# A change to a kernel

A Trainium2 kernel in raw Bass. Each change is traced through the code before it is run; then its result is given, and at the end why.

## The inputs

From the reference program:

~~~python
kernel_name = 'mk_seq_preln_d1_jaxref_r8_38cda3'
_drawn_inputs = setup_inputs
def setup_inputs(seed: int=0):
    np.random.seed(seed)
    _w = jnp.asarray
    def _L0_attn_setup():
        import jax, jax.numpy as jnp
        import numpy as np
        HEADS, D_MODEL, D_V = (16, 128, 64)
        D_K = D_MODEL // HEADS
        key = jax.random.key(seed)
        k1, k2, k3, k4, k5 = jax.random.split(key, 5)
        B, T = (2, 256)
        s = 1.0 / np.sqrt(D_MODEL)
        return {'x': jax.random.normal(k1, (B, T, D_MODEL), dtype=jnp.float32), 'Wq': jax.random.normal(k2, (D_MODEL, HEADS * D_K), dtype=jnp.float32) * s, 'Wk': jax.random.normal(k3, (D_MODEL, HEADS * D_K), dtype=jnp.float32) * s, 'Wv': jax.random.normal(k4, (D_MODEL, HEADS * D_V), dtype=jnp.float32) * s, 'Wo': jax.random.normal(k5, (HEADS * D_V, D_MODEL), dtype=jnp.float32) * (1.0 / np.sqrt(HEADS * D_V))}
    _L0_attn_in = _L0_attn_setup()
    def _L0_ffn_setup():
        import jax, jax.numpy as jnp
        import numpy as np
        NUM_EXPERTS = 8
        EXPERT_CAPACITY = 2.0
        key = jax.random.key(seed)
        k1, k2, k3, k4 = jax.random.split(key, 4)
        B, T, C, H, E = (4, 512, 128, 512, NUM_EXPERTS)
        x = jax.random.normal(k1, (B, T, C), jnp.float32)
        gate_w = jax.random.normal(k2, (C, E), jnp.float32) * 0.02
        w1 = jax.random.normal(k3, (E, C, H), jnp.float32) * 0.02
        w2 = jax.random.normal(k4, (E, H, C), jnp.float32) * 0.02
        return {'x': x, 'gate_w': gate_w, 'w1': w1, 'w2': w2}
    _L0_ffn_in = _L0_ffn_setup()
    _d = {'L0_attn_x': _L0_attn_in['x'], 'L0_attn_Wq': _L0_attn_in['Wq'], 'L0_attn_Wk': _L0_attn_in['Wk'], 'L0_attn_Wv': _L0_attn_in['Wv'], 'L0_attn_Wo': _L0_attn_in['Wo'], 'L0_ffn_gate_w': _L0_ffn_in['gate_w'], 'L0_ffn_w1': _L0_ffn_in['w1'], 'L0_ffn_w2': _L0_ffn_in['w2']}
    _x0 = _d['L0_attn_x']
    _d['L0_attn_x'] = jax.random.normal(jax.random.fold_in(jax.random.key(seed), 1), (16, 256, 128), dtype=_x0.dtype)
    del _x0
    return _d
def setup_inputs(seed=0):
    import zlib
    import numpy as np
    out = dict(_drawn_inputs(seed))
    spreads = {}
    factors = {'L0_ffn_gate_w': 5.358, 'L0_ffn_w1': 4.79, 'L0_ffn_w2': 4.711}
    for name, (base, spread) in spreads.items():
        noise = np.random.default_rng([zlib.crc32(name.encode()), seed]).standard_normal(out[name].shape)
        drawn = base * np.exp(spread * noise) if base else spread * noise
        out[name] = jnp.asarray(drawn.astype(out[name].dtype))
    for name, factor in factors.items():
        out[name] = (out[name] * factor).astype(out[name].dtype)
    return out
~~~

## The kernel

This version passes the check below. Parts that the changes do not touch are left out, as marked.

~~~python
import numpy as np
import concourse.bass as bass
from concourse import mybir
from contextlib import ExitStack
F32 = mybir.dt.float32
F32R = mybir.dt.float32r
BF16 = mybir.dt.bfloat16
U32 = mybir.dt.uint32
ALU = mybir.AluOpType
ACT = mybir.ActivationFunctionType
AX = mybir.AxisListType
P = 128
B, T, D = 16, 256, 128
TB = T // P
H, DK, DV = 16, 8, 64
HG = 4
G = H // HG
ROWS = P // HG
HALF = P // 2
UNITS = B * G
E, FF = 8, 512
CAP = 2 * T // E
HC = FF // P
EPS = 1e-5
MASKED = -1e30
RING = 2
def has(index, n):
    return not isinstance(index, int) or 0 <= index < n
def await_count(engine, sem, count):
    if not isinstance(count, int) or count > 0:
        engine.wait_ge(sem, count)
def bcast(ap, axis, n):
    ap = ap.unsqueeze(axis)
    shape = list(ap.shape)
    shape[axis] = n
    return ap.broadcast_to(shape)
def f32(ap):
    return ap.bitcast(F32)
def block_kernel(nc, x, w_q, w_k, w_v, w_o, gate_w, w1, w2, out):
    x_tiles = x.rearrange("b (t p) d -> p (b t) d", p=P)
    out_tiles = out.rearrange("b (t p) d -> p (b t) d", p=P)
    with ExitStack() as ctx:
        def sb(name, shape, dt=F32, scope=ctx):
            return scope.enter_context(nc.sbuf_tensor(name, shape, dt))
        def sem(name, scope=ctx):
            return scope.enter_context(nc.semaphore(name))
        x_all = sb("x_all", [P, B * TB, D])
        xg_hi = sb("xg_hi", [P, B * TB, D], F32R)
        xg_lo = sb("xg_lo", [P, B * TB, D], F32R)
        gate_logit = sb("gate_logit", [P, B * TB, E])
        ident = sb("ident", [P, P])
        w1_raw = sb("w1_raw", [P, E, FF])
        with nc.sbuf_tensor("k_diag_even", [P, G, HG, T], F32R) as k_diag_even:
            pass
        w2_sb = sb("w2_sb", [P, E, HC, D])
        experts_loaded = sem("experts_loaded")
        attention(nc, x_tiles, w_q, w_k, w_v, w_o, gate_w, w1, w2,
                  x_all, xg_hi, xg_lo, gate_logit, ident, w1_raw, w2_sb, k_diag_even, experts_loaded)
        experts(nc, out_tiles, x_all, xg_hi, xg_lo, gate_logit, ident, w1_raw, w2_sb,
                experts_loaded)
def attention(nc, x_tiles, w_q, w_k, w_v, w_o, gate_w, w1, w2,
              x_all, xg_hi, xg_lo, gate_logit, ident, w1_raw, w2_sb, k_diag_even, experts_loaded):
    with ExitStack() as ctx:
        def sb(name, shape, dt=F32):
            return ctx.enter_context(nc.sbuf_tensor(name, shape, dt))
        def ps(name, shape):
            return ctx.enter_context(nc.psum_tensor(name, shape, F32))
        def sem(name):
            return ctx.enter_context(nc.semaphore(name))
# ... lines 70 to 95 left out
        xn2 = sb("xn2", [P, TB, D])
# ... lines 97 to 105 left out
        q_rows = nc.dram_tensor("q_rows", [H, 4, DK, T], F32).ap()
        k_rows = nc.dram_tensor("k_rows", [H, 4, DK, T], F32).ap()
# ... lines 108 to 118 left out
        XPARTS = (0, 1, 4, 8, 12, 16)
# ... lines 120 to 165 left out
        xn2_ready = sem("xn2_ready")
        x2T_done = sem("x2T_done")
        x2T_ready = sem("x2T_ready")
        xg_hi_done = sem("xg_hi_done")
        xg_lo_done = sem("xg_lo_done")
        gate_done = sem("gate_done")
        gate_ready = sem("gate_ready")
        QK_STORES = 16 * 8
        QK_LOADS = 16 * (1 + HG)
        Q_HI, Q_LO = (0, q_rows, (0, 1)), (0, q_rows, (2, 3))
        K_HI, K_LO = (1, k_rows, (0, 2)), (1, k_rows, (1, 3))
        def store_rows(engine, source, rows):
            w, to, copies = rows
            for copy in copies:
                engine.dma_start(to[:, copy, :, :], f32(source[:, w, :])).then_inc(qk_stored, 16)
        def batches(engine, batch):
            for b in range(-2, 4):
                batch(b, b % 2)
            with engine.Fori(2, (B - 2) // 2) as pair:
                for k in range(2):
                    batch(pair * 2 + k, k)
            for b in range(B - 2, B + 3):
                batch(b, b % 2)
        block = ctx.enter_context(nc.Block())
        @block.sync
        def _(sp):
            def load_x(i):
                part = slice(XPARTS[i] * TB, XPARTS[i + 1] * TB)
                sp.dma_start(x_all[:, part, :], x_tiles[:, part, :]).then_inc(x_loaded[i], 16)
            load_x(0)
            sp.dma_start(wqk_raw[:, 0, :], w_q).then_inc(wqk_loaded, 16)
            sp.dma_start(wqk_raw[:, 1, :], w_k).then_inc(wqk_loaded, 16)
            sp.dma_start(wv_raw[:, :], w_v).then_inc(wv_loaded, 16)
            load_x(1)
            sp.dma_start(wo_sb[:, :, :], w_o.rearrange("(c p) n -> p c n", p=P)).then_inc(wo_loaded, 16)
            sp.dma_start(gate_sb[:, :], gate_w).then_inc(wo_loaded, 16)
            for b in range(B):
                sp.wait_ge(qk_hi_done, b + 1)
                await_count(sp, qk_loaded, QK_LOADS * b)
                store_rows(sp, qk_hi, Q_HI)
                if b > 0:
                    store_rows(sp, qk_hi, K_HI)
                sp.wait_ge(qk_lo_done, b + 1)
                store_rows(sp, qk_lo, Q_LO)
                if b > 0:
                    store_rows(sp, qk_lo, K_LO)
                sp.wait_ge(qk_stored, QK_STORES * (b + 1))
                if b < RING:
                    sp.wait_ge(zeroed, b + 1)
                await_count(sp, s1_done, G * (b - 1))
                sp.dma_start(f32(qT[b % RING][:, :, :]),
                             q_rows.rearrange("(j i) r d t -> (i r d) j t", j=G)).then_inc(qk_loaded, 16)
                for i in range(HG):
                    sp.dma_start(f32(k_diag[b % RING][i * ROWS:(i + 1) * ROWS, :, i, :]),
                                 k_rows.rearrange("(j i) r d t -> i (r d) j t", j=G)[i]).then_inc(qk_loaded, 16)
                if b == 0:
                    for i in range(2, len(XPARTS) - 1):
                        load_x(i)
                if b == 1:
                    sp.dma_start(w1_raw[:, :, :], w1.rearrange("e c h -> c e h")).then_inc(experts_loaded, 16)
            sp.wait_ge(s1_done, G * (B - 1))
            sp.dma_start(w2_sb[:, :, :, :], w2.rearrange("e (k p) c -> p e k c", p=P)).then_inc(experts_loaded, 16)
        @block.gpsimd
        def _(pool):
            nc.gpsimd.memset(ident[:, :], 0.0).then_inc(consts, 1)
            nc.gpsimd.memset(ident_bf[:, :], 0.0).then_inc(consts, 1)
            nc.gpsimd.memset(causal[:, :], 0.0).then_inc(consts, 1)
            nc.gpsimd.memset(neg_half[:, :], -0.5)
            nc.gpsimd.memset(eps_sb[:, :], EPS).then_inc(consts, 1)
            pool.wait_ge(consts, 4)
            for m in (ident, ident_bf):
                nc.gpsimd.affine_select(out=m[:, :], in_=m[:, :], compare_op=ALU.not_equal, fill=1.0, base=0,
                                        pattern=[[-1, P]], channel_multiplier=1).then_inc(consts2, 1)
            nc.gpsimd.affine_select(out=causal[:, :], in_=causal[:, :], compare_op=ALU.is_ge, fill=MASKED,
                                    base=0, pattern=[[-1, P]], channel_multiplier=1).then_inc(consts2, 1)
            def zeros_and_masks():
                nc.gpsimd.memset(f32(k_diag[0][:, :, :, :]), 0.0).then_inc(zeroed, 1)
# ... lines 243 to 301 left out
        def _(act):
            act.wait_ge(wqk_loaded, 32)
            for w in range(2):
                nc.scalar.activation(wqk_hi[:, w, :], wqk_raw[:, w, :], ACT.Copy,
                                     scale=(DK ** -0.5 if w == 0 else 1.0)).then_inc(w_hi, 1)
            def exps(r, block_, scores, keys, first, done):
                for i in range(HG):
                    last = nc.scalar.activation(
                        prob[r][:, first + i * keys:first + (i + 1) * keys], scores[:, i, :], ACT.Exp,
                        bias=neg_max[:, r, block_, i:i + 1], accum_out=sums[:, r, block_, i:i + 1])
                last.then_inc(done, 1)
            def batch(b, par):
                for j in range(G):
                    u = b * G + j
                    r1, r2, rm = (j + 1) % RING, j % RING, (j + 1) % RING
                    if has(u + 1, UNITS):
                        act.wait_ge(max0, u + 2)
                        await_count(act, normed, u * 2)
                        exps(r1, 0, s0_ps, P, 0, exp0)
                    if j == 2 and has(b + 2, B):
                        act.wait_ge(xT_done, b + 3)
                        nc.scalar.activation(xT_hi[par][:, :], misc_ps[0][:, 0:T], ACT.Copy).then_inc(xT_hi_done, 1)
                    if j == 3 and has(b + 2, B):
                        act.wait_ge(qk_done, b + 3)
                        await_count(act, qk_stored, QK_STORES * (b + 2))
                        nc.scalar.activation(qk_hi[:, :, :], misc_ps[0][:, :].rearrange("p (a t) -> p a t", a=2),
                                             ACT.Copy).then_inc(qk_hi_done, 1)
                        if isinstance(b, int) and b == -2:
                            act.wait_ge(qk_hi_done, 1)
                            store_rows(act, qk_hi, K_HI)
                            act.wait_ge(wv_loaded, 16)
                            nc.scalar.activation(wv_hi[:, :], wv_raw[:, :], ACT.Copy).then_inc(w_hi, 1)
                            act.wait_ge(qk_lo_done, 1)
                            store_rows(act, qk_lo, K_LO)
                    if has(u - 1, UNITS):
                        act.wait_ge(t_done, (u - 1) * 3 + 1)
                        await_count(act, ctx_done, u - 2)
                        nc.scalar.activation(probT[rm][:, 0:512], t_ps[rm][:, :], ACT.Copy).then_inc(t_act, 1)
                    if has(u + 1, UNITS):
                        act.wait_ge(max1, u + 2)
                        exps(r1, 1, s1_ps, T, HG * P, exp1)
                    if has(u - 1, UNITS):
                        act.wait_ge(t_done, (u - 1) * 3 + 2)
                        nc.scalar.activation(probT[rm][:, 512:1024], t_ps[1 - rm][:, :], ACT.Copy).then_inc(t_act, 1)
                    if has(u + 2, UNITS):
                        w, q = u + 2, (j + 2) % G
                        vb = par if j < 2 else 1 - par
                        act.wait_ge(v_done, w + 1)
                        await_count(act, ctx_done, w - q - G)
                        nc.scalar.activation(v_sb[vb][:, q % 2, (q // 2) * 512:(q // 2 + 1) * 512],
                                             misc_ps[0][:, :], ACT.Copy).then_inc(v_ready, 1)
                    if j == 1 and has(b - 2, B):
                        act.wait_ge(xn2_ready, b - 1)
                        nc.scalar.activation(xg_hi[:, bass.ds((b - 2) * TB, TB), :], xn2[:, :, :],
                                             ACT.Copy).then_inc(xg_hi_done, 1)
            batches(act, batch)
        @block.vector
        def _(dve):
            def norm_stats(src, bn, mv, bn_done, bn_count, stats_done):
                nc.vector.memset(holds_wait[:, :], 0.0)
                for tb in range(TB):
                    last = nc.vector.bn_stats(bn[:, tb, :], src(tb))
                last.then_inc(bn_done, 1)
                dve.wait_ge(bn_done, bn_count)
                nc.vector.memset(holds_wait[:, :], 0.0)
                for tb in range(TB):
                    last = nc.vector.bn_aggr(mv[:, tb, :], bn[:, tb, :])
                last.then_inc(stats_done, 1)
            def norm(dst, src, mv, rstd, done):
                for tb in range(TB):
                    last = nc.vector.tensor_scalar(dst[:, tb, :], src(tb), mv[:, tb, 0:1], rstd[:, tb:tb + 1],
                                                   ALU.subtract, ALU.mult)
                last.then_inc(done, 1)
            def split_qk_weights():
                dve.wait_ge(w_hi, 2)
                nc.vector.scalar_tensor_tensor(out=wqk_lo[:, 0, :], in0=wqk_raw[:, 0, :], scalar=DK ** -0.5,
                                               in1=f32(wqk_hi[:, 0, :]), op0=ALU.mult, op1=ALU.subtract).then_inc(w_lo, 1)
                nc.vector.tensor_tensor(wqk_lo[:, 1, :], wqk_raw[:, 1, :], f32(wqk_hi[:, 1, :]),
                                        ALU.subtract).then_inc(w_lo, 1)
            def batch(b, par):
                for j in range(G):
# ... lines 383 to 415 left out
                    if j == 0 and has(b - 2, B):
                        dve.wait_ge(rstd2_done, b - 1)
                        await_count(dve, x2T_done, b - 2)
                        await_count(dve, xg_lo_done, b - 2)
                        norm(xn2, lambda tb: x_all[:, (b - 2) * TB + tb, :], mv2, rstd2, xn2_ready)
                    if j == 0 and has(b - 3, B):
                        dve.wait_ge(gate_done, b - 2)
# ... lines 423 to 428 left out
                    if j == 2 and has(b + 2, B):
                        dve.wait_ge(xT_hi_done, b + 3)
                        nc.vector.tensor_tensor(xT_lo[par][:, :], misc_ps[0][:, 0:T], f32(xT_hi[par][:, :]),
                                                ALU.subtract).then_inc(xT_ready, 1)
                    if j == 3 and has(b + 2, B):
                        dve.wait_ge(qk_hi_done, b + 3)
                        nc.vector.tensor_tensor(qk_lo[:, :, :], misc_ps[0][:, :].rearrange("p (a t) -> p a t", a=2),
                                                f32(qk_hi[:, :, :]), ALU.subtract).then_inc(qk_lo_done, 1)
                        if isinstance(b, int) and b == -2:
                            dve.wait_ge(w_hi, 3)
                            nc.vector.tensor_tensor(wv_lo[:, :], wv_raw[:, :], f32(wv_hi[:, :]), ALU.subtract).then_inc(w_lo, 1)
                    if j == 2 and has(b - 2, B):
                        dve.wait_ge(xg_hi_done, b - 1)
                        tiles = bass.ds((b - 2) * TB, TB)
                        nc.vector.tensor_tensor(xg_lo[:, tiles, :], xn2[:, :, :], f32(xg_hi[:, tiles, :]),
                                                ALU.subtract).then_inc(xg_lo_done, 1)
                    if has(u - 2, UNITS):
                        dve.wait_ge(ctx_done, u - 1)
                        await_count(dve, wo_done, u - 3)
# ... lines 448 to 463 left out
            def split_product(out_, w_h, w_l, x_h, x_l):
                nc.tensor.matmul(out_, w_h, x_h, start=True, stop=False)
                nc.tensor.matmul(out_, w_h, x_l, start=False, stop=False)
                return nc.tensor.matmul(out_, w_l, x_h, start=False, stop=True)
# ... lines 468 to 594 left out
                        nc.tensor.matmul(s0_ps[:, :, :], qT[kb][:, q, 0:P], k_diag[kb][:, q, :, 0:P], start=False, stop=True,
                                         skip_group_check=True).then_inc(s0_done, 1)
            batches(pe, batch)
def experts(nc, out_tiles, x_all, xg_hi, xg_lo, gate_logit, ident, w1_raw, w2_sb, experts_loaded):
    with ExitStack() as ctx:
        def sb(name, shape, dt=F32):
            return ctx.enter_context(nc.sbuf_tensor(name, shape, dt))
        def ps(name, shape):
            return ctx.enter_context(nc.psum_tensor(name, shape, F32))
        def sem(name):
            return ctx.enter_context(nc.semaphore(name))
        TILES = B * TB
        EP = E // 2
        QB = 4
        LB = 2
        LOADS = B // LB
        STEPS = range(-4, B + 2)
        LAST = B - QB
        w1_hi = sb("w1_hi", [P, E, FF], F32R)
        w1_lo = sb("w1_lo", [P, E, FF], F32R)
# ... lines 615 to 619 left out
        left = sb("left", [P, T])
        top8 = sb("top8", [P, CAP // 8, 8])
        top_at = sb("top_at", [P, CAP // 8, 8], U32)
        tok_row = sb("tok_row", [P, CAP], BF16)
        tok_twice = sb("tok_twice", [P, 2, CAP])
        prob_twice = sb("prob_twice", [P, 2, CAP])
        slot_tok = sb("slot_tok", [P, EP, B])
        slot_prob = sb("slot_prob", [P, EP, B])
        tok_no = sb("tok_no", [P, TB])
        col_no = sb("col_no", [P, T], BF16)
        toks = [sb(f"toks{r}", [P, LB, E * CAP], BF16) for r in range(RING)]
        pick = [sb(f"pick{r}", [P, TB, E * CAP], F32R) for r in range(RING)]
        xin_hi = [sb(f"xin_hi{r}", [P, E, QB, CAP], F32R) for r in range(RING)]
        xin_lo = [sb(f"xin_lo{r}", [P, E, QB, CAP], F32R) for r in range(RING)]
        hT = [w1_raw[:, r * EP:(r + 1) * EP, :].rearrange("p (h a) (k n) -> p h (a k) n", h=2, n=QB * CAP)
              for r in range(RING)]
        y_sb = [sb(f"y_sb{r}", [P, QB, D]) for r in range(RING)]
        y_parts = [sb(f"y_parts{r}", [P, QB, EP, 2, D], F32R) for r in range(RING)]
        place = [sb(f"place{r}", [P, EP, T], F32R) for r in range(RING)]
        tok_rows = nc.dram_tensor("tok_rows", [P, CAP], BF16).ap()
        pick_hi_ps = [ps(f"pick_hi_ps{r}", [P, E, CAP]) for r in range(RING)]
        pick_lo_ps = [ps(f"pick_lo_ps{r}", [P, E, CAP]) for r in range(RING)]
        h_ps = [ps(f"h_ps{r}", [P, 2, QB * CAP]) for r in range(RING)]
        y_ps = ps("y_ps", [P, QB, D])
        out_ps = ps("out_ps", [P, TB, 2, D])
        last_place = [part[:, :, :].rearrange("p t (a n) -> p (t a) n", a=2) for part in pick]
        last_out_ps = [to[:, :, :].rearrange("p (t a e) s -> p t a (e s)", t=TB, a=2)
                       for to in (*pick_hi_ps, *pick_lo_ps)]
        def out_ps_of(b):
            return out_ps[:, :, :, :] if b < LAST else last_out_ps[b - LAST]
        def place_of(b):
            return place[b % RING][:, :, :] if b < B - RING else last_place[b % RING]
        numbered = sem("numbered")
        route = sem("route")
        weight_done = sem("weight_done")
        probsT_done = sem("probsT_done")
        rounds = sem("rounds")
        found = sem("found")
        row_ready = sem("row_ready")
        row_stored = sem("row_stored")
        toks_loaded = [sem(f"toks_loaded{i}") for i in range(LOADS)]
        twice_ready = sem("twice_ready")
        twiceT_done = sem("twiceT_done")
        slots_ready = sem("slots_ready")
        w1_hi_done = sem("w1_hi_done")
        w1_ready = sem("w1_ready")
        pick_ready = sem("pick_ready")
        pick_done = sem("pick_done")
        xin_hi_ready = sem("xin_hi_ready")
        xin_lo_ready = sem("xin_lo_ready")
        h_done = sem("h_done")
# ... lines 671 to 680 left out
        block = ctx.enter_context(nc.Block())
        @block.sync
        def _(sp):
            sp.wait_ge(row_ready, 1)
            sp.dma_start(tok_rows, tok_row[:, :]).then_inc(row_stored, 16)
            sp.wait_ge(row_stored, 16)
            rows = tok_rows.rearrange("(b e) s -> b (e s)", e=E)
            for i in range(LOADS):
                await_count(sp, pick_ready, (i - 1) * LB)
                sp.dma_start(toks[i % RING][:, :, :],
                             bcast(rows[i * LB:(i + 1) * LB, :], 0, P)).then_inc(toks_loaded[i], 16)
            with sp.Fori(0, B) as b:
                sp.wait_ge(out_ready, b + 1)
                sp.dma_start(out_tiles[:, bass.ds(b * TB, TB), :], x_all[:, bass.ds(b * TB, TB), :]).then_inc(stored, 16)
            sp.wait_ge(stored, 16 * B)
        @block.gpsimd
        def _(pool):
            nc.gpsimd.iota(tok_no[:, :], pattern=[[P, TB]], base=0, channel_multiplier=1,
                           allow_small_or_imprecise_dtypes=True).then_inc(numbered, 1)
            nc.gpsimd.iota(col_no[:, :], pattern=[[1, T]], base=0, channel_multiplier=0,
                           allow_small_or_imprecise_dtypes=True).then_inc(numbered, 1)
            pool.wait_ge(experts_loaded, 32)
            for ep in range(EP):
                pair = slice(2 * ep, 2 * ep + 2)
                pool.wait_ge(w1_hi_done, ep + 1)
                nc.gpsimd.tensor_tensor(w1_lo[:, pair, :], w1_raw[:, pair, :], f32(w1_hi[:, pair, :]),
                                        ALU.subtract).then_inc(w1_ready, 1)
            for m in range(B):
                parts = y_parts[m // QB % RING]
                pool.wait_ge(y_hi_ready, m + 1)
                nc.gpsimd.tensor_tensor(parts[:, :, m % EP, 1, :], y_sb[m % RING][:, :, :],
                                        f32(parts[:, :, m % EP, 0, :]), ALU.subtract).then_inc(y_lo_ready, 1)
        @block.scalar
        def _(act):
            act.wait_ge(route, 2)
            nc.scalar.activation(shifted[:, :, :], shifted[:, :, :], ACT.Exp).then_inc(weight_done, 1)
            act.wait_ge(experts_loaded, 32)
            for ep in range(EP):
                pair = slice(2 * ep, 2 * ep + 2)
                nc.scalar.activation(w1_hi[:, pair, :], w1_raw[:, pair, :], ACT.Copy).then_inc(w1_hi_done, 1)
            def split_y(m):
                act.wait_ge(y_ready, m + 1)
                await_count(act, out_done, (m // QB - 1) * QB)
                nc.scalar.activation(y_parts[m // QB % RING][:, :, m % EP, 0, :], y_sb[m % RING][:, :, :],
                                     ACT.Copy).then_inc(y_hi_ready, 1)
            for n in STEPS:
                b = n + 4
                if has(b, B):
                    act.wait_ge(pick_done, b + 1)
                    await_count(act, h_done, (b // QB - 1) * 16)
                    nc.scalar.activation(xin_hi[b // QB % RING][:, :, b % QB, :], pick_hi_ps[b % RING][:, :, :],
                                         ACT.Copy).then_inc(xin_hi_ready, 1)
                m = n - 2
                if has(n, B):
                    if n < RING:
                        act.wait_ge(w1_ready, EP // RING * (n + 1))
                    await_count(act, y_done, n - 1)
                    for k in range(4):
                        if k == 2 and has(m, B):
                            split_y(m)
                        act.wait_ge(h_done, 4 * n + k + 1)
                        nc.scalar.activation(hT[n % RING][:, k // 2, 2 * (k % 2):2 * (k % 2) + 2, :],
                                             h_ps[k % 2][:, :, :], ACT.Gelu).then_inc(h_ready, 1)
                elif has(m, B):
                    split_y(m)
        @block.vector
        def _(dve):
# ... lines 748 to 764 left out
            for k in range(CAP // 8):
# ... lines 766 to 769 left out
                if k < CAP // 8 - 1:
                    dve.wait_ge(found, k + 1)
                    nc.vector.match_replace(out=left[:, :], in_to_replace=top8[:, k, :], in_values=left[:, :],
                                            imm_value=-1.0).then_inc(rounds, 1)
            dve.wait_ge(found, CAP // 8)
            at = top_at[:, :, :].rearrange("p k s -> p (k s)")
            nc.vector.tensor_copy(tok_row[:, :], at).then_inc(row_ready, 1)
            nc.vector.tensor_copy(tok_twice[:, :, :], bcast(at, 1, 2)).then_inc(twice_ready, 1)
            nc.vector.tensor_copy(prob_twice[:, :, :],
                                  bcast(top8[:, :, :].rearrange("p k s -> p (k s)"), 1, 2)).then_inc(twice_ready, 1)
            dve.wait_ge(twiceT_done, 1)
            for to, source in ((slot_tok, h_ps[1][:, 0, 0:P]), (slot_prob, h_ps[1][:, 0, P:2 * P])):
                by_pair = source.rearrange("p (b ep h) -> p h ep b", b=B, h=2)
                for half in range(2):
                    rows = slice(half * CAP, (half + 1) * CAP)
                    nc.vector.tensor_copy(to[rows, :, :], by_pair[rows, half, :, :]).then_inc(slots_ready, 1)
            dve.wait_ge(numbered, 2)
            def picks(b):
                if has(b, B):
                    if b % LB == 0:
                        dve.wait_ge(toks_loaded[b // LB], 16)
                    await_count(dve, pick_done, b - 1)
                    for tb in range(TB):
                        last = nc.vector.tensor_scalar(pick[b % RING][:, tb, :], toks[b // LB % RING][:, b % LB, :],
                                                       tok_no[:, tb:tb + 1], None, ALU.is_equal)
                    last.then_inc(pick_ready, 1)
            def placing(b):
                for ep in range(EP):
                    last = nc.vector.tensor_scalar(place_of(b)[:, ep, :], col_no[:, :],
                                                   slot_tok[:, ep, b:b + 1], None, ALU.is_equal)
                last.then_inc(place_ready, 1)
            def add_out(b):
                tiles = slice(b * TB, (b + 1) * TB)
                dve.wait_ge(out_done, b + 1)
                nc.vector.tensor_tensor(x_all[:, tiles, :], out_ps_of(b)[:, :, 0, :], x_all[:, tiles, :],
                                        ALU.add).then_inc(out_hi_added, 1)
                dve.wait_ge(out_hi_added, b + 1)
                nc.vector.tensor_tensor(x_all[:, tiles, :], out_ps_of(b)[:, :, 1, :], x_all[:, tiles, :],
                                        ALU.add).then_inc(out_ready, 1)
            picks(0)
            for n in STEPS:
                picks(n + 5)
                b = n + 4
                if has(b, B):
                    dve.wait_ge(pick_done, b + 1)
                    await_count(dve, h_done, (b // QB - 1) * 16)
                    nc.vector.tensor_copy(xin_lo[b // QB % RING][:, :, b % QB, :], pick_lo_ps[b % RING][:, :, :]).then_inc(xin_lo_ready, 1)
                b = n - 5
                if has(b, LAST):
                    add_out(b)
# ... lines 820 to 822 left out
                    placing(b)
                b = n
                if B - RING <= b < B:
                    dve.wait_ge(pick_done, B)
                    placing(b)
                m = n - 1
                if has(m, B):
                    if m == 0:
                        dve.wait_ge(slots_ready, 4)
                    dve.wait_ge(y_done, m + 1)
                    await_count(dve, y_lo_ready, m - 1)
# ... lines 834 to 839 left out
        def _(pe):
            def out_product(b, pairs):
                for tb in range(TB):
                    for ep in pairs:
                        last = nc.tensor.matmul(out_ps_of(b)[:, tb, :, :], place_of(b)[:, ep, tb * P:(tb + 1) * P],
                                                y_parts[b // QB % RING][:, b % QB, ep, :, :],
                                                start=(ep == 0 and (b < LAST or tb == 0)), stop=(ep == EP - 1),
                                                skip_group_check=b >= LAST)
                return last
# ... lines 849 to 854 left out
            nc.tensor.transpose(h_ps[1][:, 0, P:2 * P], prob_twice[:, :, :].rearrange("p h s -> p (h s)"),
                                ident[:, :]).then_inc(twiceT_done, 1)
            for n in STEPS:
                b = n + 4
                if has(b, B):
                    pe.wait_ge(pick_ready, b + 1)
                    await_count(pe, xin_hi_ready, b - 1)
                    await_count(pe, xin_lo_ready, b - 1)
                    for part, to in ((xg_hi, pick_hi_ps[b % RING]), (xg_lo, pick_lo_ps[b % RING])):
                        for tb in range(TB):
                            last = nc.tensor.matmul(to[:, :, :], part[:, b * TB + tb, :], pick[b % RING][:, tb, :],
                                                    start=(tb == 0), stop=(tb == TB - 1))
                    last.then_inc(pick_done, 1)
                if has(n, B):
                    if n == 0:
                        pe.wait_ge(slots_ready, 4)
                    if n < EP:
                        pe.wait_ge(w1_ready, n + 1)
                    quarter = n // QB
                    pe.wait_ge(xin_hi_ready, (quarter + 1) * QB)
                    pe.wait_ge(xin_lo_ready, (quarter + 1) * QB)
                    for k in range(4):
                        e = 2 * (n % EP) + k // 2
                        await_count(pe, h_ready, 4 * n + k - 1)
                        for c in range(2):
                            hidden = slice((2 * (k % 2) + c) * P, (2 * (k % 2) + c + 1) * P)
                            xh = xin_hi[quarter % RING][:, e, :, :].rearrange("p b s -> p (b s)")
                            xl = xin_lo[quarter % RING][:, e, :, :].rearrange("p b s -> p (b s)")
                            to = h_ps[k % 2][:, c, :]
                            nc.tensor.matmul(to, w1_hi[:, e, hidden], xh, start=True, stop=False)
                            nc.tensor.matmul(to, w1_hi[:, e, hidden], xl, start=False, stop=False)
                            last = nc.tensor.matmul(to, w1_lo[:, e, hidden], xh, start=False, stop=True)
                        last.then_inc(h_done, 1)
                b = n - 5
                if has(b, LAST):
                    pe.wait_ge(place_ready, b + 1)
                    pe.wait_ge(y_lo_ready, (b // QB + 1) * EP)
                    await_count(pe, out_ready, b)
                    out_product(b, range(EP)).then_inc(out_done, 1)
                m = n - 1
                if has(m, B):
# ... lines 896 to 914 left out
INPUTS = ["L0_attn_x", "L0_attn_Wq", "L0_attn_Wk", "L0_attn_Wv", "L0_attn_Wo",
          "L0_ffn_gate_w", "L0_ffn_w1", "L0_ffn_w2"]
def kernel(**inputs):
# ... lines 918 to 921 left out
    for name in INPUTS:
        a = np.ascontiguousarray(inputs[name])
        arrays[f"in_{name}"] = a
        aps.append(nc.dram_tensor(f"in_{name}", a.shape, mybir.dt.from_np(a.dtype), kind="ExternalInput").ap())
    result = nc.dram_tensor("out_0", [B, T, D], F32, kind="ExternalOutput").ap()
# ... lines 927 to 930 left out
~~~

## The check

Each version is built for the chip and then run in the instruction-level simulator with its race detector on. The run must end, and the outputs must be finite and agree with the reference within bounds. A version can fail by a data race, a semaphore race, a deadlock, NaN or inf, wrong values, a read of memory that it has not written, or a refusal by the build. The simulator fills memory that was never written with NaN and refuses most reads of bytes that still belong to an earlier tile. The race detector takes semaphore waits and drains, with what follows from them, as order. Queue order serves between TensorE's matmuls and transposes, except in the row-tile case below; on another engine it does not order a compute instruction's write after an earlier compute instruction's read, whatever the distance. It also counts as data races, when nothing orders them, two engines on one PSUM bank and 32-partition quadrant, reads included; two matmuls from different row tiles of one tiling mode into one bank and quadrant; and two Pool instructions in which different Q7 cores both read or both write the same 16 partitions, the cores being counted from each operand's start partition. A wait on an engine's compute instruction covers its earlier compute instructions. Most reads of SBUF or PSUM bytes last written under another tensor's name are refused, padding included.

## Change 1, to the kernel above

~~~diff
--- before.py
+++ after.py
@@ -45,8 +45,6 @@
         def sem(name, scope=ctx):
             return scope.enter_context(nc.semaphore(name))
         x_all = sb("x_all", [P, B * TB, D])
-        xg_hi = sb("xg_hi", [P, B * TB, D], F32R)
-        xg_lo = sb("xg_lo", [P, B * TB, D], F32R)
         gate_logit = sb("gate_logit", [P, B * TB, E])
         ident = sb("ident", [P, P])
         w1_raw = sb("w1_raw", [P, E, FF])
@@ -54,12 +52,14 @@
             pass
         w2_sb = sb("w2_sb", [P, E, HC, D])
         experts_loaded = sem("experts_loaded")
+        xn2_stored = sem("xn2_stored")
+        xn2_rows = nc.dram_tensor("xn2_rows", [B * T, D], F32).ap()
         attention(nc, x_tiles, w_q, w_k, w_v, w_o, gate_w, w1, w2,
-                  x_all, xg_hi, xg_lo, gate_logit, ident, w1_raw, w2_sb, k_diag_even, experts_loaded)
-        experts(nc, out_tiles, x_all, xg_hi, xg_lo, gate_logit, ident, w1_raw, w2_sb,
-                experts_loaded)
+                  x_all, xn2_rows, gate_logit, ident, w1_raw, w2_sb, k_diag_even, experts_loaded, xn2_stored)
+        experts(nc, out_tiles, x_all, xn2_rows, gate_logit, ident, w1_raw, w2_sb,
+                experts_loaded, xn2_stored)
 def attention(nc, x_tiles, w_q, w_k, w_v, w_o, gate_w, w1, w2,
-              x_all, xg_hi, xg_lo, gate_logit, ident, w1_raw, w2_sb, k_diag_even, experts_loaded):
+              x_all, xn2_rows, gate_logit, ident, w1_raw, w2_sb, k_diag_even, experts_loaded, xn2_stored):
     with ExitStack() as ctx:
         def sb(name, shape, dt=F32):
             return ctx.enter_context(nc.sbuf_tensor(name, shape, dt))
@@ -166,8 +166,6 @@
         xn2_ready = sem("xn2_ready")
         x2T_done = sem("x2T_done")
         x2T_ready = sem("x2T_ready")
-        xg_hi_done = sem("xg_hi_done")
-        xg_lo_done = sem("xg_lo_done")
         gate_done = sem("gate_done")
         gate_ready = sem("gate_ready")
         QK_STORES = 16 * 8
@@ -199,7 +197,13 @@
             load_x(1)
             sp.dma_start(wo_sb[:, :, :], w_o.rearrange("(c p) n -> p c n", p=P)).then_inc(wo_loaded, 16)
             sp.dma_start(gate_sb[:, :], gate_w).then_inc(wo_loaded, 16)
+            def store_tokens(b):
+                sp.wait_ge(xn2_ready, b + 1)
+                sp.dma_start(xn2_rows[b * T:(b + 1) * T, :].rearrange("(t p) d -> p t d", p=P),
+                             xn2[:, :, :]).then_inc(xn2_stored, 16)
             for b in range(B):
+                if b >= 4:
+                    store_tokens(b - 4)
                 sp.wait_ge(qk_hi_done, b + 1)
                 await_count(sp, qk_loaded, QK_LOADS * b)
                 store_rows(sp, qk_hi, Q_HI)
@@ -223,8 +227,11 @@
                         load_x(i)
                 if b == 1:
                     sp.dma_start(w1_raw[:, :, :], w1.rearrange("e c h -> c e h")).then_inc(experts_loaded, 16)
+            store_tokens(B - 4)
             sp.wait_ge(s1_done, G * (B - 1))
             sp.dma_start(w2_sb[:, :, :, :], w2.rearrange("e (k p) c -> p e k c", p=P)).then_inc(experts_loaded, 16)
+            for b in range(B - 3, B):
+                store_tokens(b)
         @block.gpsimd
         def _(pool):
             nc.gpsimd.memset(ident[:, :], 0.0).then_inc(consts, 1)
@@ -350,10 +357,6 @@
                         await_count(act, ctx_done, w - q - G)
                         nc.scalar.activation(v_sb[vb][:, q % 2, (q // 2) * 512:(q // 2 + 1) * 512],
                                              misc_ps[0][:, :], ACT.Copy).then_inc(v_ready, 1)
-                    if j == 1 and has(b - 2, B):
-                        act.wait_ge(xn2_ready, b - 1)
-                        nc.scalar.activation(xg_hi[:, bass.ds((b - 2) * TB, TB), :], xn2[:, :, :],
-                                             ACT.Copy).then_inc(xg_hi_done, 1)
             batches(act, batch)
         @block.vector
         def _(dve):
@@ -416,7 +419,7 @@
                     if j == 0 and has(b - 2, B):
                         dve.wait_ge(rstd2_done, b - 1)
                         await_count(dve, x2T_done, b - 2)
-                        await_count(dve, xg_lo_done, b - 2)
+                        await_count(dve, xn2_stored, (b - 2) * 16)
                         norm(xn2, lambda tb: x_all[:, (b - 2) * TB + tb, :], mv2, rstd2, xn2_ready)
                     if j == 0 and has(b - 3, B):
                         dve.wait_ge(gate_done, b - 2)
@@ -437,11 +440,6 @@
                         if isinstance(b, int) and b == -2:
                             dve.wait_ge(w_hi, 3)
                             nc.vector.tensor_tensor(wv_lo[:, :], wv_raw[:, :], f32(wv_hi[:, :]), ALU.subtract).then_inc(w_lo, 1)
-                    if j == 2 and has(b - 2, B):
-                        dve.wait_ge(xg_hi_done, b - 1)
-                        tiles = bass.ds((b - 2) * TB, TB)
-                        nc.vector.tensor_tensor(xg_lo[:, tiles, :], xn2[:, :, :], f32(xg_hi[:, tiles, :]),
-                                                ALU.subtract).then_inc(xg_lo_done, 1)
                     if has(u - 2, UNITS):
                         dve.wait_ge(ctx_done, u - 1)
                         await_count(dve, wo_done, u - 3)
@@ -595,7 +593,7 @@
                         nc.tensor.matmul(s0_ps[:, :, :], qT[kb][:, q, 0:P], k_diag[kb][:, q, :, 0:P], start=False, stop=True,
                                          skip_group_check=True).then_inc(s0_done, 1)
             batches(pe, batch)
-def experts(nc, out_tiles, x_all, xg_hi, xg_lo, gate_logit, ident, w1_raw, w2_sb, experts_loaded):
+def experts(nc, out_tiles, x_all, xn2_rows, gate_logit, ident, w1_raw, w2_sb, experts_loaded, xn2_stored):
     with ExitStack() as ctx:
         def sb(name, shape, dt=F32):
             return ctx.enter_context(nc.sbuf_tensor(name, shape, dt))
@@ -606,9 +604,8 @@
         TILES = B * TB
         EP = E // 2
         QB = 4
-        LB = 2
-        LOADS = B // LB
-        STEPS = range(-4, B + 2)
+        GATHERS = 3
+        STEPS = range(-1, B + 2)
         LAST = B - QB
         w1_hi = sb("w1_hi", [P, E, FF], F32R)
         w1_lo = sb("w1_lo", [P, E, FF], F32R)
@@ -620,51 +617,48 @@
         left = sb("left", [P, T])
         top8 = sb("top8", [P, CAP // 8, 8])
         top_at = sb("top_at", [P, CAP // 8, 8], U32)
-        tok_row = sb("tok_row", [P, CAP], BF16)
         tok_twice = sb("tok_twice", [P, 2, CAP])
         prob_twice = sb("prob_twice", [P, 2, CAP])
         slot_tok = sb("slot_tok", [P, EP, B])
         slot_prob = sb("slot_prob", [P, EP, B])
-        tok_no = sb("tok_no", [P, TB])
+        row_base = sb("row_base", [P, EP, B])
+        slot_row = sb("slot_row", [P, EP, B], U32)
         col_no = sb("col_no", [P, T], BF16)
-        toks = [sb(f"toks{r}", [P, LB, E * CAP], BF16) for r in range(RING)]
-        pick = [sb(f"pick{r}", [P, TB, E * CAP], F32R) for r in range(RING)]
-        xin_hi = [sb(f"xin_hi{r}", [P, E, QB, CAP], F32R) for r in range(RING)]
-        xin_lo = [sb(f"xin_lo{r}", [P, E, QB, CAP], F32R) for r in range(RING)]
+        xs = [sb(f"xs{r}", [P, QB, D]) for r in range(GATHERS)]
+        xin_hi = [sb(f"xin_hi{r}", [P, 2, QB, CAP], F32R) for r in range(RING)]
+        xin_lo = [sb(f"xin_lo{r}", [P, 2, QB, CAP], F32R) for r in range(RING)]
         hT = [w1_raw[:, r * EP:(r + 1) * EP, :].rearrange("p (h a) (k n) -> p h (a k) n", h=2, n=QB * CAP)
               for r in range(RING)]
         y_sb = [sb(f"y_sb{r}", [P, QB, D]) for r in range(RING)]
         y_parts = [sb(f"y_parts{r}", [P, QB, EP, 2, D], F32R) for r in range(RING)]
-        place = [sb(f"place{r}", [P, EP, T], F32R) for r in range(RING)]
-        tok_rows = nc.dram_tensor("tok_rows", [P, CAP], BF16).ap()
-        pick_hi_ps = [ps(f"pick_hi_ps{r}", [P, E, CAP]) for r in range(RING)]
-        pick_lo_ps = [ps(f"pick_lo_ps{r}", [P, E, CAP]) for r in range(RING)]
+        place = [sb(f"place{r}", [P, EP, T], F32R) for r in range(2 * RING)]
+        xin_ps = ps("xin_ps", [P, QB, 2 * CAP])
         h_ps = [ps(f"h_ps{r}", [P, 2, QB * CAP]) for r in range(RING)]
         y_ps = ps("y_ps", [P, QB, D])
         out_ps = ps("out_ps", [P, TB, 2, D])
-        last_place = [part[:, :, :].rearrange("p t (a n) -> p (t a) n", a=2) for part in pick]
-        last_out_ps = [to[:, :, :].rearrange("p (t a e) s -> p t a (e s)", t=TB, a=2)
-                       for to in (*pick_hi_ps, *pick_lo_ps)]
+        last_ps = [ps(f"last_ps{i}", [P, TB, 2, D]) for i in range(QB - 1)]
         def out_ps_of(b):
-            return out_ps[:, :, :, :] if b < LAST else last_out_ps[b - LAST]
+            if b < LAST:
+                return out_ps[:, :, :, :]
+            if b < B - 1:
+                return last_ps[b - LAST][:, :, :, :]
+            return xin_ps[:, :, :].rearrange("p (t a) d -> p t a d", t=TB)
         def place_of(b):
-            return place[b % RING][:, :, :] if b < B - RING else last_place[b % RING]
+            return place[b % RING if b < B - RING else b % RING + RING][:, :, :]
         numbered = sem("numbered")
         route = sem("route")
         weight_done = sem("weight_done")
         probsT_done = sem("probsT_done")
         rounds = sem("rounds")
         found = sem("found")
-        row_ready = sem("row_ready")
-        row_stored = sem("row_stored")
-        toks_loaded = [sem(f"toks_loaded{i}") for i in range(LOADS)]
+        rows_ready = sem("rows_ready")
+        gathered = [sem(f"gathered{r}") for r in range(GATHERS)]
         twice_ready = sem("twice_ready")
         twiceT_done = sem("twiceT_done")
         slots_ready = sem("slots_ready")
         w1_hi_done = sem("w1_hi_done")
         w1_ready = sem("w1_ready")
-        pick_ready = sem("pick_ready")
-        pick_done = sem("pick_done")
+        xin_done = sem("xin_done")
         xin_hi_ready = sem("xin_hi_ready")
         xin_lo_ready = sem("xin_lo_ready")
         h_done = sem("h_done")
@@ -681,21 +675,13 @@
         block = ctx.enter_context(nc.Block())
         @block.sync
         def _(sp):
-            sp.wait_ge(row_ready, 1)
-            sp.dma_start(tok_rows, tok_row[:, :]).then_inc(row_stored, 16)
-            sp.wait_ge(row_stored, 16)
-            rows = tok_rows.rearrange("(b e) s -> b (e s)", e=E)
-            for i in range(LOADS):
-                await_count(sp, pick_ready, (i - 1) * LB)
-                sp.dma_start(toks[i % RING][:, :, :],
-                             bcast(rows[i * LB:(i + 1) * LB, :], 0, P)).then_inc(toks_loaded[i], 16)
             with sp.Fori(0, B) as b:
                 sp.wait_ge(out_ready, b + 1)
                 sp.dma_start(out_tiles[:, bass.ds(b * TB, TB), :], x_all[:, bass.ds(b * TB, TB), :]).then_inc(stored, 16)
             sp.wait_ge(stored, 16 * B)
         @block.gpsimd
         def _(pool):
-            nc.gpsimd.iota(tok_no[:, :], pattern=[[P, TB]], base=0, channel_multiplier=1,
+            nc.gpsimd.iota(row_base[:, :, :], pattern=[[0, EP], [T, B]], base=0, channel_multiplier=0,
                            allow_small_or_imprecise_dtypes=True).then_inc(numbered, 1)
             nc.gpsimd.iota(col_no[:, :], pattern=[[1, T]], base=0, channel_multiplier=0,
                            allow_small_or_imprecise_dtypes=True).then_inc(numbered, 1)
@@ -705,7 +691,20 @@
                 pool.wait_ge(w1_hi_done, ep + 1)
                 nc.gpsimd.tensor_tensor(w1_lo[:, pair, :], w1_raw[:, pair, :], f32(w1_hi[:, pair, :]),
                                         ALU.subtract).then_inc(w1_ready, 1)
+            def gathers(n):
+                if has(n, B):
+                    await_count(pool, xin_done, n - GATHERS + 1)
+                    for q in range(QB):
+                        b = n // QB * QB + q
+                        nc.gpsimd.indirect_dma_start(
+                            xs[n % GATHERS][:, q, :], None, xn2_rows,
+                            bass.IndirectOffsetOnAxis(ap=slot_row[:, n % EP, b:b + 1], axis=0)).then_inc(gathered[n % GATHERS], 16)
+            pool.wait_ge(xn2_stored, 16 * B)
+            pool.wait_ge(rows_ready, 1)
+            for n in range(GATHERS - 1):
+                gathers(n)
             for m in range(B):
+                gathers(m + GATHERS - 1)
                 parts = y_parts[m // QB % RING]
                 pool.wait_ge(y_hi_ready, m + 1)
                 nc.gpsimd.tensor_tensor(parts[:, :, m % EP, 1, :], y_sb[m % RING][:, :, :],
@@ -724,11 +723,11 @@
                 nc.scalar.activation(y_parts[m // QB % RING][:, :, m % EP, 0, :], y_sb[m % RING][:, :, :],
                                      ACT.Copy).then_inc(y_hi_ready, 1)
             for n in STEPS:
-                b = n + 4
-                if has(b, B):
-                    act.wait_ge(pick_done, b + 1)
-                    await_count(act, h_done, (b // QB - 1) * 16)
-                    nc.scalar.activation(xin_hi[b // QB % RING][:, :, b % QB, :], pick_hi_ps[b % RING][:, :, :],
+                w = n + 1
+                if has(w, B):
+                    act.wait_ge(xin_done, w + 1)
+                    await_count(act, h_done, 4 * (w - 1))
+                    nc.scalar.activation(xin_hi[w % RING][:, :, :, :], xin_ps[:, :, :].rearrange("p b (h s) -> p h b s", h=2),
                                          ACT.Copy).then_inc(xin_hi_ready, 1)
                 m = n - 2
                 if has(n, B):
@@ -773,7 +772,6 @@
                                             imm_value=-1.0).then_inc(rounds, 1)
             dve.wait_ge(found, CAP // 8)
             at = top_at[:, :, :].rearrange("p k s -> p (k s)")
-            nc.vector.tensor_copy(tok_row[:, :], at).then_inc(row_ready, 1)
             nc.vector.tensor_copy(tok_twice[:, :, :], bcast(at, 1, 2)).then_inc(twice_ready, 1)
             nc.vector.tensor_copy(prob_twice[:, :, :],
                                   bcast(top8[:, :, :].rearrange("p k s -> p (k s)"), 1, 2)).then_inc(twice_ready, 1)
@@ -784,15 +782,8 @@
                     rows = slice(half * CAP, (half + 1) * CAP)
                     nc.vector.tensor_copy(to[rows, :, :], by_pair[rows, half, :, :]).then_inc(slots_ready, 1)
             dve.wait_ge(numbered, 2)
-            def picks(b):
-                if has(b, B):
-                    if b % LB == 0:
-                        dve.wait_ge(toks_loaded[b // LB], 16)
-                    await_count(dve, pick_done, b - 1)
-                    for tb in range(TB):
-                        last = nc.vector.tensor_scalar(pick[b % RING][:, tb, :], toks[b // LB % RING][:, b % LB, :],
-                                                       tok_no[:, tb:tb + 1], None, ALU.is_equal)
-                    last.then_inc(pick_ready, 1)
+            dve.wait_ge(slots_ready, 2)
+            nc.vector.tensor_tensor(slot_row[:, :, :], slot_tok[:, :, :], row_base[:, :, :], ALU.add).then_inc(rows_ready, 1)
             def placing(b):
                 for ep in range(EP):
                     last = nc.vector.tensor_scalar(place_of(b)[:, ep, :], col_no[:, :],
@@ -806,14 +797,13 @@
                 dve.wait_ge(out_hi_added, b + 1)
                 nc.vector.tensor_tensor(x_all[:, tiles, :], out_ps_of(b)[:, :, 1, :], x_all[:, tiles, :],
                                         ALU.add).then_inc(out_ready, 1)
-            picks(0)
             for n in STEPS:
-                picks(n + 5)
-                b = n + 4
-                if has(b, B):
-                    dve.wait_ge(pick_done, b + 1)
-                    await_count(dve, h_done, (b // QB - 1) * 16)
-                    nc.vector.tensor_copy(xin_lo[b // QB % RING][:, :, b % QB, :], pick_lo_ps[b % RING][:, :, :]).then_inc(xin_lo_ready, 1)
+                w = n + 1
+                if has(w, B):
+                    dve.wait_ge(xin_hi_ready, w + 1)
+                    await_count(dve, h_done, 4 * (w - 1))
+                    nc.vector.tensor_tensor(xin_lo[w % RING][:, :, :, :], xin_ps[:, :, :].rearrange("p b (h s) -> p h b s", h=2),
+                                            f32(xin_hi[w % RING][:, :, :, :]), ALU.subtract).then_inc(xin_lo_ready, 1)
                 b = n - 5
                 if has(b, LAST):
                     add_out(b)
@@ -823,7 +813,6 @@
                     placing(b)
                 b = n
                 if B - RING <= b < B:
-                    dve.wait_ge(pick_done, B)
                     placing(b)
                 m = n - 1
                 if has(m, B):
@@ -855,31 +844,27 @@
             nc.tensor.transpose(h_ps[1][:, 0, P:2 * P], prob_twice[:, :, :].rearrange("p h s -> p (h s)"),
                                 ident[:, :]).then_inc(twiceT_done, 1)
             for n in STEPS:
-                b = n + 4
-                if has(b, B):
-                    pe.wait_ge(pick_ready, b + 1)
-                    await_count(pe, xin_hi_ready, b - 1)
-                    await_count(pe, xin_lo_ready, b - 1)
-                    for part, to in ((xg_hi, pick_hi_ps[b % RING]), (xg_lo, pick_lo_ps[b % RING])):
-                        for tb in range(TB):
-                            last = nc.tensor.matmul(to[:, :, :], part[:, b * TB + tb, :], pick[b % RING][:, tb, :],
-                                                    start=(tb == 0), stop=(tb == TB - 1))
-                    last.then_inc(pick_done, 1)
+                w = n + 1
+                if has(w, B):
+                    pe.wait_ge(gathered[w % GATHERS], 16 * QB * (w // GATHERS + 1))
+                    await_count(pe, xin_lo_ready, w)
+                    for q in range(QB):
+                        last = nc.tensor.transpose(xin_ps[:, q, :], xs[w % GATHERS][:, q, :], ident[:, :])
+                    last.then_inc(xin_done, 1)
                 if has(n, B):
                     if n == 0:
                         pe.wait_ge(slots_ready, 4)
                     if n < EP:
                         pe.wait_ge(w1_ready, n + 1)
-                    quarter = n // QB
-                    pe.wait_ge(xin_hi_ready, (quarter + 1) * QB)
-                    pe.wait_ge(xin_lo_ready, (quarter + 1) * QB)
+                    pe.wait_ge(xin_hi_ready, n + 1)
+                    pe.wait_ge(xin_lo_ready, n + 1)
                     for k in range(4):
                         e = 2 * (n % EP) + k // 2
                         await_count(pe, h_ready, 4 * n + k - 1)
                         for c in range(2):
                             hidden = slice((2 * (k % 2) + c) * P, (2 * (k % 2) + c + 1) * P)
-                            xh = xin_hi[quarter % RING][:, e, :, :].rearrange("p b s -> p (b s)")
-                            xl = xin_lo[quarter % RING][:, e, :, :].rearrange("p b s -> p (b s)")
+                            xh = xin_hi[n % RING][:, k // 2, :, :].rearrange("p b s -> p (b s)")
+                            xl = xin_lo[n % RING][:, k // 2, :, :].rearrange("p b s -> p (b s)")
                             to = h_ps[k % 2][:, c, :]
                             nc.tensor.matmul(to, w1_hi[:, e, hidden], xh, start=True, stop=False)
                             nc.tensor.matmul(to, w1_hi[:, e, hidden], xl, start=False, stop=False)
~~~

### Trace

1. Hunks in order.
- Outer scope: `xg_hi`, `xg_lo` leave; semaphore `xn2_stored` and DRAM tensor `xn2_rows` [4096, 128] arrive.
- Attention, SP: `store_tokens` copies `xn2` to DRAM once per batch. ACT loses the `xg_hi` write and DVE the `xg_lo` write; DVE's `norm` now waits on `xn2_stored`.
- Experts, tensors: `tok_row`, `tok_no`, `toks`, `pick` leave; `row_base`, `slot_row`, `xs` (3 slots) arrive; `xin_*` shrink to one expert pair; `place` grows to 4.
- Experts, PSUM: `pick_*_ps` leave; `xin_ps` and three `last_ps` arrive.
- Pool issues indirect gathers, between its `y` subtractions.
- ACT and DVE split `xin_ps` at `w = n + 1`; PE transposes `xs`; STEPS begins at -1.

2. Space. The outer scope loses 2 * 32 * 128 * 4 = 32 KiB. In experts, `pick` (8 KiB), `toks` (4 KiB) and 24 KiB of `xin` go, while `xs` (6 KiB) and two more `place` (8 KiB) come, so SBUF shrinks. PSUM: `xin_ps` 4*128 fp32 is one bank, `h_ps` two, `y_ps` one, `out_ps` one, `last_ps` three: 8 banks, which fits.

3. Can the stores lock attention? DVE batch b writes token batch b-2 after `await_count(dve, xn2_stored, (b - 2) * 16)`, so stores 0..b-3 must have landed. Store b-3 opens SP iteration b+1. SP iteration b before it needs `qk_hi_done` and `qk_lo_done` at b+1, produced in batch b-2, and `s1_done` at G*(b-1), which covers units of batches up to b-2. First: DVE batch 3 writes token 1 after store 0, at the head of SP iteration 4, where `xn2_ready` 1 came in batch 2. Middle: batch 8 needs store 5, in SP iteration 9. Last: batch 17 needs store 14, after the w2 load whose wait is `s1_done` 60; store 12 stands before that wait, so token 13 can be written. Nothing printed closes a cycle here. Only one store is in flight at a time, so the shared semaphore's counts are unambiguous.

4. Does the store of token batch 15 outlive attention's `xn2`? Only Pool waits for 16 * B, in the next block. Writes by ACT or DVE to bytes laid over `xn2` before anything derived from that wait would race. Whether such a tensor lies there depends on lines 70 to 95, which are left out. This stays possible, not shown.

5. Row numbers. `row_base` has pattern [[0, EP], [T, B]], so it holds 256*b. `dve.wait_ge(numbered, 2)` orders it, and `dve.wait_ge(slots_ready, 2)` covers both halves of `slot_tok`, which the loop fills first. The sum is at most 4095, exact in fp32, written to U32. Partition half*64+s is expert 2*ep+half, slot s, and the transpose puts it at column h*64+s, agreeing with `"p b (h s) -> p h b s"` and with `xin_hi[n % RING][:, k // 2, ...]`.

6. `xin_ps` sharing. PE waits `xin_lo_ready` w before overwriting; DVE waits `xin_hi_ready` w+1, hence ACT's read is over. ACT and DVE read the bank one after the other, so no two engines meet there. Slot reuse of `xin_hi` and `xin_lo`: `h_done` at 4*(w-1) means steps 0..w-2 have finished, which are the readers of that slot.

7. Final output of b = 15 into `xin_ps`. Lines 896 to 914 are left out, but the product reads `place_of(15)`, which DVE writes at step 15, after its `xin_lo` of w = 15 at step 14. A product ordered after that placement therefore follows both reads of `xin_ps`. The removed `pick_done` wait guarded the old alias on `pick`; `place[2]` and `place[3]` have no earlier user.

8. Gather ring. `gathers(n)` waits `xin_done >= n - 2`; n = 3 overwrites `xs[0]` after `xin_done` 1, the transposes of w = 0. PE waits `gathered[w % 3] >= 64 * (w // 3 + 1)`: 64 for w = 0, 128 for w = 3. Slot and count agree; the four DMAs of one group are all awaited together.

9. Does Pool issue every gather early enough? Before the loop it issues gathers 0 and 1. Iteration m = 0: `gathers(m + GATHERS - 1)` is gathers(2), whose `xin_done` count is 0 and skipped. Then `pool.wait_ge(y_hi_ready, m + 1)` waits for 1. Gather 3 comes only in iteration m = 1, behind that wait.

10. Who raises `y_hi_ready` to 1? `split_y(0)` on ACT. ACT calls it with `m = n - 2`, so at n = 2, inside the `k == 2` branch. At n = -1, 0 and 1, m is negative, and the `elif has(m, B)` branch is for n >= 16. No earlier call exists.

11. What stands before it in ACT's step 2? With w = n + 1 = 3, `act.wait_ge(xin_done, w + 1)` waits for 4. Only PE raises `xin_done`, once per w; the fourth increment follows the transposes of w = 3, at PE step 2, behind `pe.wait_ge(gathered[0], 128)`. Gather 0 gives 64; the other 64 come from gather 3.

12. Closing the chain: gather 3 needs `y_hi_ready` 1, which needs `split_y(0)`, which needs ACT past `xin_done` 4, which needs the transposes of w = 3, which need gather 3. Each link is program order on one engine or a printed wait. Two gathers ahead of the loop are one too few for ACT's order.

13. Does an engine get that far? PE step -1 transposes w = 0, step 0 w = 1, step 1 w = 2, all from gathers 0 to 2, which Pool issues without a `y` wait. ACT step 1 handles w = 2 with `h_done` 4 from step 0, then its four activations with `w1_ready` 4, already given since Pool does all `w1_lo` work before its gathers. Step 2 is reached, and PE, ACT and Pool stop there; DVE stops too, since `xin_hi_ready` 4 never comes.

14. Ranking. The circular wait of step 12 holds on every schedule, since it rests on waits and queue order alone. The possible overlap on `xn2` in step 4 needs a layout that is not printed. Operand shapes, banks and indices showed no refusal or wrong value. The forecast is a hang in the expert block at step 2, before any output tile is stored.

Verdict before the run: it deadlocks (chance of passing: 3 in 100).

### Result

The version failed with a data race.

~~~text
RaceCondition: Single-core race (core 0)
WRITE(w1_lo) without proper synchronization with prior op READ(xn2) that updates xn2_stored to 256, but this WRITE only waited on xn2_stored >= 240. The prior op is SDMA packets on HWDGE queue of SP (qSPDynamicHW) engines 0,1,2,3,4,5,6,7,8,9,10,11,12,13,14,15 (#231 on engine 0).
Prior Instruction I-379 :  SP DMACopy wait:S[xn2_ready]>=16 out=[dt.float32@xn2_rows_set+491520:[[128, 128], [16384, 2], [1, 128]]] in=[dt.float32@xn2_set:[[256, 128], [128, 2], [1, 128]]] queue=qSPDynamicHW mode=Copy oob_is_err=True cce_op=AluOpType.bypass single_packet=False ant_dge_precooked=True  update:S[xn2_stored]+=16
Current Instruction I-4297 :  PL TensorTensor wait:S[w1_hi_done]>=2 out=[dt.float32r@w1_lo_set+1024:[[4096, 128], [1, 1024]]] in=[dt.float32@w1_raw_set+1024:[[4096, 128], [1, 1024]], dt.float32@w1_hi_set+1024:[[4096, 128], [1, 1024]]] op=AluOpType.subtract  update:S[w1_ready]++1
~~~

## Trying a fix

Step 4 left this open: I-379, SP's store of token batch 15, reads `xn2` and raises `xn2_stored` to 256, while Pool's `w1_lo` write I-4297 is ordered only after 240. Pool's 256 wait must precede those writes. Steps 9 to 12 hold too; each gather must be issued one iteration earlier.

~~~diff
--- before.py
+++ after.py
@@ -687,4 +687,5 @@
                            allow_small_or_imprecise_dtypes=True).then_inc(numbered, 1)
             pool.wait_ge(experts_loaded, 32)
+            pool.wait_ge(xn2_stored, 16 * B)
             for ep in range(EP):
                 pair = slice(2 * ep, 2 * ep + 2)
@@ -700,10 +701,9 @@
                             xs[n % GATHERS][:, q, :], None, xn2_rows,
                             bass.IndirectOffsetOnAxis(ap=slot_row[:, n % EP, b:b + 1], axis=0)).then_inc(gathered[n % GATHERS], 16)
-            pool.wait_ge(xn2_stored, 16 * B)
             pool.wait_ge(rows_ready, 1)
-            for n in range(GATHERS - 1):
+            for n in range(GATHERS):
                 gathers(n)
             for m in range(B):
-                gathers(m + GATHERS - 1)
+                gathers(m + GATHERS)
                 parts = y_parts[m // QB % RING]
                 pool.wait_ge(y_hi_ready, m + 1)
~~~

The moved wait orders every `w1_lo` write, and the gathers, after all sixteen stores. Gathers 0 to 2 now precede the loop, and gather m + 3 precedes the wait for `y_hi_ready` m + 1; it needs `xin_done` m + 1, which PE reaches at step m - 1 without that split. No space or semaphore total changes. The main risk is a race or wrong value in the gather or final-output path, which the first race hid. Chance of passing: 80 in 100.

The patched version passed the check.

The run confirms that both edits together pass the check; it was not run on a chip, and neither was tested alone. The moved wait cures the race. It orders only Pool's writes and what follows from them; that no ACT or DVE write of the expert block needed the same wait rests on the pass, since the layout is not fully printed. It gives up the overlap of the `w1_lo` subtractions with the last store of `xn2`, the only one that the count of 240 left open, while the DRAM gathers that the change introduced stay. A wait for 256 at the end of SP's attention program would be another place to mend the race.

## Why change 1 failed

The deciding rule is in the Trainium skill's DMA page: a DMA's place in issue order or in a queue does not show that it is done; only the full completion count does. Before the change the printed readers of `xn2` were compute instructions, ACT's `xg_hi` copy and DVE's `xg_lo` subtraction. A chip is exposed too: a late read would store `w1_lo` bytes as tokens.

The trace in hindsight. Step 4 reached the hazard and then left it. It said "Only Pool waits for 16 * B" and suspected writes "by ACT or DVE". It did not check where Pool's wait stood: the printed `w1_lo` loop preceded it. The exact layout depends on lines left out, but that nothing printed waited for the last store before that loop could be read off.

Step 14 then ranked the hang first because it is certain, although `w1_lo` is written before any gather; the race comes earlier.

The hang of steps 9 to 13 stands on the printed code, but no run reached it. The patched version lacks it, since gather 3 is issued in iteration 0, before the first wait for `y_hi_ready`. Its pass does not show by itself that the old order hung. The space, bank and semaphore counts of steps 2, 3 and 8 recount correctly.

To carry over. When a change makes a DMA the last reader of a scoped buffer, look for a wait on its full final count before the scope's bytes are written again; a wait that stands later on the writing engine does not cover that engine's earlier writes.
